# A change to a kernel

A Trainium2 kernel in Tile for eight cores. Each change is traced through the code before it is run; then its result is given, and at the end why.

## The reference

~~~python
import numpy as np
import jax
import jax.numpy as jnp
def _softmax(x, axis=-1):
    return jax.nn.softmax(x, axis=axis)
def _gelu(x):
    return jax.nn.gelu(x, approximate=True)
def _silu(x):
    return jax.nn.silu(x)
def _sigmoid(x):
    return jax.nn.sigmoid(x)
def _layernorm(x, axis=-1, eps=1e-05):
    m = jnp.mean(x, axis=axis, keepdims=True)
    v = jnp.var(x, axis=axis, keepdims=True)
    return (x - m) / jnp.sqrt(v + eps)
def _scatter_add(tgt, idx, src, axis=0):
    return tgt.at[idx].add(src)
def _segment_sum(src, seg, n):
    return jax.ops.segment_sum(src, seg, n)
kernel_name = 'mk_adaln_d1_jaxref_r4_969ac7'
def setup_float32(seed: int=0):
    np.random.seed(seed)
    _w = jnp.asarray
    def _L0_attn_setup():
        import jax, jax.numpy as jnp
        import numpy as np
        HIDDEN = 512
        NUM_HEADS = 16
        HEAD_DIM = HIDDEN // NUM_HEADS
        RANK = 64
        BATCH = 1
        SEQ = 512
        key = jax.random.key(0)
        k1, k2, k3, k4, k5 = jax.random.split(key, 5)
        s_in = 0.02
        return {'hidden_states': jax.random.normal(k1, (BATCH, SEQ, HIDDEN), jnp.float32), 'Wq': jax.random.normal(k2, (RANK, HIDDEN), jnp.float32) * s_in, 'Wk': jax.random.normal(k3, (RANK, HIDDEN), jnp.float32) * s_in, 'Wv': jax.random.normal(k4, (HIDDEN, HIDDEN), jnp.float32) * s_in, 'Wo': jax.random.normal(k5, (HIDDEN, HIDDEN), jnp.float32) * s_in}
    _L0_attn_in = _L0_attn_setup()
    def _L0_ffn_setup():
        import math
        import jax, jax.numpy as jnp
        import numpy as np
        DIM = 512
        RANK = 8
        B, T = (4, 1024)
        def _orthogonal(key, n):
            a = jax.random.normal(key, (n, n), dtype=jnp.float32)
            q, r = jnp.linalg.qr(a)
            q = q * jnp.sign(jnp.diagonal(r))[None, :]
            return q
        key = jax.random.key(0)
        kx, kf = jax.random.split(key)
        x = jax.random.normal(kx, (B, T, DIM), dtype=jnp.float32)
        fkeys = jax.random.split(kf, RANK)
        factors = jnp.stack([_orthogonal(fkeys[r], DIM) * (r + 1) ** (-0.5) for r in range(RANK)])
        bias = jnp.zeros((DIM,), dtype=jnp.float32)
        return {'x': x, 'factors': factors, 'bias': bias}
    _L0_ffn_in = _L0_ffn_setup()
    _L0_c = _w((lambda *s: np.random.randn(*s).astype(np.float32) * 0.05)(4, 512))
    _L0_wmod = _w((lambda *s: np.random.randn(*s).astype(np.float32) * 0.05)(512, 6 * 512) * 512 ** (-0.5))
    _d = {'L0_attn_hidden_states': _L0_attn_in['hidden_states'], 'L0_attn_Wq': _L0_attn_in['Wq'], 'L0_attn_Wk': _L0_attn_in['Wk'], 'L0_attn_Wv': _L0_attn_in['Wv'], 'L0_attn_Wo': _L0_attn_in['Wo'], 'L0_ffn_factors': _L0_ffn_in['factors'], 'L0_ffn_bias': _L0_ffn_in['bias'], 'L0_c': _L0_c, 'L0_wmod': _L0_wmod}
    _x0 = _d['L0_attn_hidden_states']
    _d['L0_attn_hidden_states'] = jax.random.normal(jax.random.fold_in(jax.random.key(0), 1), (4, 1024, 512), dtype=_x0.dtype)
    del _x0
    return _d
def reference_float32(L0_attn_hidden_states, L0_attn_Wq, L0_attn_Wk, L0_attn_Wv, L0_attn_Wo, L0_ffn_factors, L0_ffn_bias, L0_c, L0_wmod):
    def _L0_attn_ref(hidden_states, Wq, Wk, Wv, Wo):
        import jax, jax.numpy as jnp
        import numpy as np
        HIDDEN = 512
        NUM_HEADS = 16
        HEAD_DIM = HIDDEN // NUM_HEADS
        RANK = 64
        BATCH = 1
        SEQ = 512
        b, s, _ = hidden_states.shape
        qf = hidden_states @ Wq.T
        kf = hidden_states @ Wk.T
        head_f = jnp.ones((NUM_HEADS, RANK), hidden_states.dtype)
        scores = jnp.einsum('hr,bir,bjr->bhij', head_f, qf, kf)
        attn = jax.nn.softmax(scores.astype(jnp.float32), axis=-1).astype(hidden_states.dtype)
        v = (hidden_states @ Wv.T).reshape(b, s, NUM_HEADS, HEAD_DIM).transpose(0, 2, 1, 3)
        out = jnp.einsum('bhij,bhjd->bhid', attn, v)
        out = out.transpose(0, 2, 1, 3).reshape(b, s, HIDDEN)
        return out @ Wo.T
    def _L0_ffn_ref(x, factors, bias):
        import math
        import jax, jax.numpy as jnp
        import numpy as np
        DIM = 512
        RANK = 8
        B, T = (4, 1024)
        def _orthogonal(key, n):
            a = jax.random.normal(key, (n, n), dtype=jnp.float32)
            q, r = jnp.linalg.qr(a)
            q = q * jnp.sign(jnp.diagonal(r))[None, :]
            return q
        rank = factors.shape[0]
        mixed = jnp.einsum('btd,rde->bte', x, factors)
        mixed = mixed / math.sqrt(rank) + bias
        return mixed
    x = L0_attn_hidden_states
    mod = (_silu(L0_c) @ L0_wmod).reshape(L0_c.shape[0], 6, 1, -1)
    sa, ca, ga, sb, cb, gb = (mod[:, 0], mod[:, 1], mod[:, 2], mod[:, 3], mod[:, 4], mod[:, 5])
    ga = (2 * (ga >= 0) - 1) * jnp.maximum(jnp.abs(ga), 0.25)
    gb = (2 * (gb >= 0) - 1) * jnp.maximum(jnp.abs(gb), 0.25)
    h = _layernorm(x, axis=-1) * (1 + ca) + sa
    x = x + ga * _L0_attn_ref(h, L0_attn_Wq, L0_attn_Wk, L0_attn_Wv, L0_attn_Wo)
    h = _layernorm(x, axis=-1) * (1 + cb) + sb
    x = x + gb * _L0_ffn_ref(h, L0_ffn_factors, L0_ffn_bias)
    return x
_drawn_inputs = setup_float32
def setup_float32(seed=0):
    import zlib
    import numpy as np
    out = dict(_drawn_inputs(seed))
    spreads = {'L0_ffn_bias': (0.0, 0.877)}
    factors = {'L0_attn_Wq': 7.96, 'L0_attn_Wk': 7.449, 'L0_attn_Wv': 7.243, 'L0_attn_Wo': 7.234}
    for name, (base, spread) in spreads.items():
        noise = np.random.default_rng([zlib.crc32(name.encode()), seed]).standard_normal(out[name].shape)
        drawn = base * np.exp(spread * noise) if base else spread * noise
        out[name] = jnp.asarray(drawn.astype(out[name].dtype))
    for name, factor in factors.items():
        out[name] = (out[name] * factor).astype(out[name].dtype)
    return out
def setup_inputs():
    return {k: jnp.asarray(v).astype(jnp.bfloat16) for k, v in setup_float32(0).items()}
def reference(**inputs):
    out = reference_float32(**{k: v.astype(jnp.float32) for k, v in inputs.items()})
    return jax.tree.map(lambda v: v.astype(jnp.bfloat16), out)
~~~

## The kernel

This version passes the check below.

~~~python
from concourse import bass, mybir
from concourse.libnrt import (
    PhysicalAddress,
    get_dma_mask_from_physical,
    logical_to_physical_core_id,
)
from concourse.kernels.custom_comms.operand import DstId, remote_transfer
from concourse.masks import make_identity
F32 = mybir.dt.float32
BF16 = mybir.dt.bfloat16
F16 = mybir.dt.float16
ALU = mybir.AluOpType
ACTF = mybir.ActivationFunctionType
ET = mybir.EngineType
AX = mybir.AxisListType
P = 128
D = 512
EPS = 1e-5
MAX_SCALE = 64.0
def input_shard_spec():
    cores = ("core_a", "core_b", "hbm")
    return {
        "L0_attn_hidden_states": (("core_a", "core_b"), "hbm", None),
        "L0_attn_Wo": (("core_b", "hbm"), None),
        "L0_ffn_factors": (None, ("core_b", "hbm"), None),
        "L0_wmod": (None, cores),
    }
class Route:
    def __init__(self, arm):
        self.arm = arm
        self.rank = arm.logical % 8
        self.first = arm.logical - self.rank
    def phys(self, rank):
        return logical_to_physical_core_id(self.first + rank, self.arm.node_id_4)
    def mask(self, rank):
        return get_dma_mask_from_physical(self.arm.pa.phys, self.phys(rank))
    def mask_between(self, src, dst):
        return get_dma_mask_from_physical(self.phys(src), self.phys(dst))
    def dst(self, rank):
        pa = PhysicalAddress.from_phys(self.phys(rank))
        return DstId(rid=pa.rid, pnc=pa.pnc)
    def die_masks(self):
        first = self.rank - self.rank % 4
        taken, res = 0, {}
        for k in sorted(
            range(first, first + 4), key=lambda k: (bin(self.mask(k)).count("1"), k)
        ):
            free = self.mask(k) & ~taken
            mine = [e for e in range(16) if free >> e & 1][:4]
            assert len(mine) == 4
            res[k] = sum(1 << e for e in mine)
            taken |= res[k]
        return res
def split(mask, n):
    engines = [e for e in range(16) if mask >> e & 1]
    return [sum(1 << e for e in engines[k::n]) for k in range(n)]
def arms(tc, engines):
    for arm in tc.SwitchCoreId(engines, n=256):
        yield Route(arm)
def kernel(tc, ins, outs):
    nc = tc.nc
    with (
        tc.sbuf_pool(name="const", bufs=1) as cp,
        tc.sbuf_pool(name="work", bufs=2) as wp,
        tc.psum_pool(name="ps", bufs=1) as pp,
        tc.manual_schedule(
            engines={ET.PE, ET.Activation, ET.DVE, ET.Pool, ET.SP}
        ),
    ):
        build(tc, nc, ins, outs[0], cp, wp, pp)
def build(tc, nc, ins, out, cp, wp, pp):
    def ps(tag, shape, dt, name):
        return pp.tile(shape, dt, name=name, tag=tag)
    def sb(shape, dt, name):
        return cp.tile(shape, dt, name=name)
    c_sb = sb([4, D], BF16, "c_sb")
    x_sb = sb([P, 4, D], BF16, "x_sb")
    wm_sb = sb([P, 4, 384], BF16, "wm_sb")
    wqk_sb = sb([P, D], BF16, "wqk_sb")
    wo_sb = sb([P, D], BF16, "wo_sb")
    wv_sb = sb([P, 4, D], BF16, "wv_sb")
    f_sb = sb([P, 8, D], BF16, "f_sb")
    bias_sb = sb([P, D], BF16, "bias_sb")
    x_in = ins["L0_attn_hidden_states"]
    nc.scalar.dma_start(out=c_sb[:], in_=ins["L0_c"][:, :])
    nc.sync.dma_start(out=x_sb[:, 0, :], in_=x_in[0, 0:P, :])
    nc.sync.dma_start(
        out=wm_sb[:], in_=ins["L0_wmod"][:, :].rearrange("(t p) c -> p t c", p=P)
    )
    for t in range(1, 4):
        nc.sync.dma_start(out=x_sb[:, t, :], in_=x_in[0, t * P : (t + 1) * P, :])
    nc.sync.dma_start(out=wqk_sb[0:64, :], in_=ins["L0_attn_Wq"][:, :])
    nc.sync.dma_start(out=wqk_sb[64:128, :], in_=ins["L0_attn_Wk"][:, :])
    nc.sync.dma_start(out=wo_sb[:], in_=ins["L0_attn_Wo"][:, :])
    for h in range(2):
        nc.sync.dma_start(
            out=wv_sb[:, :, h * 256 : (h + 1) * 256],
            in_=ins["L0_attn_Wv"][:, h * 256 : (h + 1) * 256].rearrange("(t p) d -> p t d", p=P),
        )
    id_b = sb([P, P], BF16, "id_b")
    id_h = sb([P, P], F16, "id_h")
    ones_row = sb([1, P], F16, "ones_row")
    ones_col = sb([P, 1], BF16, "ones_col")
    mhalf = sb([P, 4], F32, "mhalf")
    wake = sb([1, 1], F32, "wake")
    make_identity(nc, id_b[:])
    nc.vector.memset(wake[:], 0.0)
    nc.vector.memset(ones_row[:], 1.0)
    nc.vector.memset(ones_col[:], 1.0)
    nc.vector.memset(mhalf[:], -0.5)
    nc.scalar.activation(wake[:], wake[:], ACTF.Exp)
    nc.vector.tensor_copy(id_h[:], id_b[:])
    zeros = sb([P, D], BF16, "zeros")
    nc.vector.memset(zeros[:], 0.0)
    def spin(n):
        idle_ps = ps("x", [P, D], F32, "idle_ps")
        for _ in range(n):
            nc.tensor.matmul(idle_ps[:], lhsT=id_b[:], rhs=zeros[:], start=True, stop=True)
    def load_factors(lo, hi):
        nc.vector.memset(f_sb[0:1, lo:hi, 0:1], 0.0)
        for g in range(lo, hi, 2):
            nc.sync.dma_start(
                out=f_sb[:, g : g + 2, :],
                in_=ins["L0_ffn_factors"][g : g + 2, :, :].rearrange("r d e -> d r e"),
            )
    mrow = sb([1, 3072], F16, "mrow")
    grow = sb([8, 384], BF16, "grow")
    wvo = sb([P, 4, 4, P], BF16, "wvo")
    fsum = sb([P, 4, D], BF16, "fsum")
    ka = [sb([65, D], F16, f"ka{h}") for h in range(2)]
    vp = [sb([P, 4, D], BF16, f"vp{h}") for h in range(2)]
    recv = sb([P, 8, 4, D], BF16, "recv")
    qa = sb([65, D], F16, "qa")
    kb = sb([P, D], F16, "kb")
    q2 = sb([P, D], F16, "q2")
    for h in range(2):
        nc.vector.memset(ka[h][64:65, :], MAX_SCALE)
    shared = [mrow, grow, wvo, fsum, ka[1], kb, vp[1], recv]
    with tc.collective(
        replica_groups=[list(range(8))], shared_outs=[s[:] for s in shared], sems=20
    ) as cc:
        s_mod, s_g, s_f, s_k = cc.sems[0:4]
        s_wvo = cc.sems[4], cc.sems[19]
        s_v = cc.sems[5:8]
        s_o = cc.sems[8:18]
        s_l = cc.sems[18]
        spin(3)
        ct_ps = ps("r", [P, 4, 4], BF16, "ct_ps")
        for t in range(4):
            nc.tensor.transpose(
                ct_ps[:, t, :], c_sb[:, t * P : (t + 1) * P], id_b[0:4, 0:4]
            )
        ce = sb([P, 4, 4], F32, "ce")
        sct = sb([P, 4, 4, 2], BF16, "sct")
        nc.scalar.activation(ce[:], ct_ps[:], ACTF.Exp, scale=-1.0)
        st = sb([P, 4, 6], F32, "st")
        ag = sb([P, 4, 2], F32, "ag")
        rstd = sb([P, 4], F32, "rstd")
        ve = sb([P, 4], F32, "ve")
        xn = sb([P, 4, D], F16, "xn")
        xt = sb([P, 4, D], F16, "xt")
        def stats(t):
            nc.vector.bn_stats(st[:, t, :], x_sb[:, t, :])
            nc.vector.bn_aggr(ag[:, t, :], st[:, t, :])
        def rsq(sl):
            nc.vector.tensor_scalar_add(ve[:, sl], ag[:, sl, 1], EPS)
            nc.gpsimd.tensor_tensor(
                out=rstd[:, sl], in0=ve[:, sl], in1=mhalf[:, sl], op=ALU.pow
            )
        def norm(t):
            nc.vector.tensor_scalar(
                out=xn[:, t, :], in0=x_sb[:, t, :], scalar1=ag[:, t, 0:1],
                scalar2=rstd[:, t : t + 1], op0=ALU.subtract, op1=ALU.mult,
            )
        def xpose(t, tag, eng):
            tp = ps(tag, [P, 4, P], F16, f"tp{t}")
            for dt in range(4):
                nc.tensor.transpose(tp[:, dt, :], xn[:, t, dt * P : (dt + 1) * P], id_h[:])
            o = xt[:, :, t * P : (t + 1) * P]
            if eng is nc.scalar:
                nc.scalar.copy(o, tp[:])
            else:
                nc.vector.tensor_copy(o, tp[:])
        stats(0)
        nc.vector.tensor_scalar_add(ce[:], ce[:], 1.0)
        nc.vector.reciprocal(ce[:], ce[:])
        for k in range(2):
            nc.vector.tensor_tensor(out=sct[:, :, :, k], in0=ct_ps[:], in1=ce[:], op=ALU.mult)
        spin(2)
        m_ps = ps("y", [8, 384], F32, "m_ps")
        for t in range(4):
            nc.tensor.matmul(
                m_ps[:], lhsT=sct[:, t, :, :].rearrange("p b k -> p (b k)"),
                rhs=wm_sb[:, t, :], start=t == 0, stop=t == 3,
            )
        spin(2)
        nc.vector.bn_stats(st[:, 1, :], x_sb[:, 1, :])
        nc.vector.bn_stats(st[:, 2, :], x_sb[:, 2, :])
        nc.vector.bn_aggr(ag[:, 1, :], st[:, 1, :])
        rsq(slice(0, 2))
        load_factors(0, 4)
        nc.vector.bn_stats(st[:, 3, :], x_sb[:, 3, :])
        nc.vector.bn_aggr(ag[:, 2, :], st[:, 2, :])
        mv = sb([8, 384], F16, "mv")
        mg = sb([8, 384], BF16, "mg")
        nc.scalar.copy(mv[:], m_ps[:])
        nc.scalar.copy(mg[:], m_ps[:])
        for src, dst, sem, to in (
            (mv, mrow, s_mod, "R S c -> S () (R c)"), (mg, grow, s_g, "R S c -> S R c")
        ):
            inc = cc.remote_dma_broadcast_einops(
                dst[:], src[:], remote_sem=sem, rearrange=to
            )
            cc.wait_inc(sem, inc, acquire=[dst[:]])
        nc.vector.bn_aggr(ag[:, 3, :], st[:, 3, :])
        rsq(slice(2, 4))
        wot = sb([P, 4, P], BF16, "wot")
        wot_ps = ps("s", [P, 4, P], BF16, "wot_ps")
        for ft in range(4):
            nc.tensor.transpose(wot_ps[:, ft, :], wo_sb[:, ft * P : (ft + 1) * P], id_b[:])
        nc.scalar.copy(wot[:], wot_ps[:])
        wqkt = sb([P, 4, P], BF16, "wqkt")
        wq_ps = ps("r", [P, 4, P], BF16, "wq_ps")
        for t in range(4):
            nc.tensor.transpose(wq_ps[:, t, :], wqk_sb[:, t * P : (t + 1) * P], id_b[:])
        nc.scalar.copy(wqkt[:], wq_ps[:])
        norm(0)
        norm(1)
        def send(pairs, local=None):
            for rt in arms(tc, [ET.Pool]):
                for to, src, dsts, sem in pairs:
                    if to == "die":
                        masks = rt.die_masks().items()
                    else:
                        peer = rt.rank ^ 1
                        masks = [(peer, m) for m in split(rt.mask(peer), len(dsts))]
                        assert sum(bin(m).count("1") for _, m in masks) == 16
                    cc.remote_dma_fused(
                        [
                            remote_transfer(
                                dst_ids=[rt.dst(k)], dma_engine_mask=m, remote_sem=sem.sem,
                                src=src, dst=dsts[n % len(dsts)](rt),
                            )
                            for n, (k, m) in enumerate(masks)
                        ],
                        local_sem=local,
                    )
        wvo_my = sb([P, 4, P], BF16, "wvo_my")
        def fuse(h, tag):
            w_ps = ps(tag, [P, 2, P], F32, f"wvo_ps{h}")
            for k in range(2):
                dt = h * 2 + k
                for ft in range(4):
                    nc.tensor.matmul(
                        w_ps[:, k, :], lhsT=wv_sb[:, ft, dt * P : (dt + 1) * P],
                        rhs=wot[:, ft, :], start=ft == 0, stop=ft == 3,
                    )
            dts = slice(h * 2, h * 2 + 2)
            nc.scalar.copy(wvo_my[:, dts, :], w_ps[:])
            send([("die", wvo_my[:, dts, :], [lambda rt: wvo[:, rt.rank % 4, dts, :]], s_wvo[h])], s_l)
            cc.wait_inc(s_wvo[h], 16, acquire=[wvo[:, :, dts, :]])
        one = ones_row[0:1, 0:1]
        mc_ps = ps("r", [P, 4, 4], F32, "mc_ps")
        def columns(k, ch, row, unit):
            for t in range(4):
                o = ch * D + t * P
                nc.tensor.matmul(
                    mc_ps[:, k, t : t + 1], lhsT=row[0:1, o : o + P], rhs=unit,
                    start=True, stop=True,
                )
        fuse(0, "y")
        xpose(0, "t", nc.scalar)
        norm(2)
        norm(3)
        load_factors(4, 8)
        fuse(1, "s")
        columns(0, 1, mrow, one)
        columns(1, 0, mrow, one)
        xpose(1, "o", nc.scalar)
        mcol = sb([P, 4, 4], F32, "mcol")
        msh = sb([P, 4], F16, "msh")
        nc.vector.tensor_scalar_add(mcol[:, 0, :], mc_ps[:, 0, :], 1.0)
        nc.vector.tensor_copy(msh[:], mc_ps[:, 1, :])
        nc.vector.tensor_copy(mcol[:, 1, :], mc_ps[:, 1, :])
        wqm = sb([P, 4, P], F16, "wqm")
        for t in range(4):
            nc.vector.tensor_scalar(
                out=wqm[:, t, :], in0=wqkt[:, t, :], scalar1=mcol[:, 0, t : t + 1],
                scalar2=None, op0=ALU.mult,
            )
        qb_ps = ps("s", [P, 1], F32, "qb_ps")
        for t in range(4):
            nc.tensor.matmul(
                qb_ps[:], lhsT=wqkt[:, t, :], rhs=msh[:, t : t + 1], start=t == 0, stop=t == 3
            )
        qb = sb([P, 1], F32, "qb")
        nc.vector.tensor_copy(qb[:], qb_ps[:])
        xpose(2, "x", nc.vector)
        xpose(3, "t", nc.scalar)
        gs = sb([8, 384], BF16, "gs")
        ga = sb([8, 384], BF16, "ga")
        qk_ps = [ps(tag, [P, 256], F32, f"qk_ps{tag}") for tag in ("o", "y")]
        def queries(h):
            for dt in range(4):
                nc.tensor.matmul(
                    qk_ps[h][:], lhsT=wqm[:, dt, :], rhs=xt[:, dt, h * 256 : (h + 1) * 256],
                    start=dt == 0, stop=dt == 3,
                )
        queries(0)
        columns(2, 4, mrow, one)
        columns(3, 3, mrow, one)
        queries(1)
        ht = sb([P, 4, D], F16, "ht")
        def mod(dt):
            nc.vector.tensor_scalar(
                out=ht[:, dt, :], in0=xt[:, dt, :], scalar1=mcol[:, 0, dt : dt + 1],
                scalar2=mcol[:, 1, dt : dt + 1], op0=ALU.mult, op1=ALU.add,
            )
        g_bc = [sb([P, D], BF16, f"g_bc{k}") for k in range(2)]
        def evac_act(dst, lo, h, to=0):
            nc.scalar.activation(
                dst[to : to + 64, h * 256 : (h + 1) * 256], qk_ps[h][lo : lo + 64, :], ACTF.Identity,
                bias=qb[lo : lo + 64, :],
            )
        def evac_dve(dst, lo, h):
            nc.vector.tensor_scalar(
                out=dst[0:64, h * 256 : (h + 1) * 256], in0=qk_ps[h][lo : lo + 64, :],
                scalar1=qb[lo : lo + 64, :], scalar2=None, op0=ALU.add,
            )
        def mod_act(dt):
            nc.scalar.activation(
                ht[:, dt, :], xt[:, dt, :], ACTF.Identity, bias=mcol[:, 1, dt : dt + 1],
                scale=mcol[:, 0, dt : dt + 1],
            )
        def gate_rows(k, ch):
            first = ch * D // 384
            cut = 384 * (first + 1) - ch * D
            nc.sync.dma_start(
                out=g_bc[k][:, 0:cut],
                in_=ga[first : first + 1, 384 - cut :].unsqueeze(1).to_broadcast([1, P, cut]),
            )
            nc.sync.dma_start(
                out=g_bc[k][:, cut:],
                in_=ga[first + 1 : first + 2, 0 : D - cut].unsqueeze(1).to_broadcast([1, P, D - cut]),
            )
        nc.vector.tensor_scalar(
            out=gs[:], in0=grow[:], scalar1=0.0, scalar2=-0.5, op0=ALU.is_ge, op1=ALU.add
        )
        nc.vector.tensor_tensor(out=ga[:], in0=grow[:], in1=gs[:], op=ALU.mult)
        f_my = sb([P, D], BF16, "f_my")
        f4 = sb([P, 4, D], F16, "f4")
        f2 = sb([P, 2, D], F16, "f2")
        def add(out_ap, a, b, eng=nc.vector):
            eng.tensor_tensor(out=out_ap, in0=a, in1=b, op=ALU.add)
        add(f4[:, 0, :], f_sb[:, 0, :], f_sb[:, 2, :], nc.gpsimd)
        add(f4[:, 1, :], f_sb[:, 1, :], f_sb[:, 3, :], nc.gpsimd)
        evac_act(ka[0], 64, 0)
        mod(0)
        mod_act(1)
        mod(2)
        nc.vector.tensor_scalar(
            out=ga[:], in0=ga[:], scalar1=0.125, scalar2=4.0, op0=ALU.max, op1=ALU.mult
        )
        evac_dve(ka[0], 64, 1)
        nc.vector.tensor_tensor(out=ga[:], in0=ga[:], in1=gs[:], op=ALU.mult)
        evac_act(qa, 0, 0)
        evac_act(q2, 0, 0, 64)
        mod_act(3)
        gate_rows(0, 2)
        send(
            [
                (
                    "peer", ka[0][0:64, :],
                    [lambda rt: ka[1][0:64, :], lambda rt: kb[64:128, :]], s_k,
                ),
            ]
        )
        cc.wait_inc(s_k, 16, acquire=[ka[1][0:64, :], kb[64:128, :]])
        nc.vector.memset(bias_sb[0:1, 0:1], 0.0)
        nc.sync.dma_start(
            out=bias_sb[:], in_=ins["L0_ffn_bias"][:].unsqueeze(0).to_broadcast([P, D])
        )
        gate_rows(1, 5)
        evac_act(qa, 0, 1)
        evac_act(q2, 0, 1, 64)
        cbsb = sb([P, 4, P], F16, "cbsb")
        def cb_rows():
            nc.gpsimd.tensor_scalar(
                out=cbsb[:, :, 0:64], in0=mcol[:, 2, :].unsqueeze(2).to_broadcast([P, 4, 64]),
                scalar1=1.0 / D, scalar2=None, op0=ALU.mult,
            )
            nc.gpsimd.tensor_copy(
                cbsb[:, :, 64:128], mcol[:, 3, :].unsqueeze(2).to_broadcast([P, 4, 64])
            )
        add(f4[:, 2:4, :], f4[:, 0:2, :], f_sb[:, 4:6, :])
        for k, plus in ((2, 1.0), (3, 0.0)):
            nc.vector.tensor_scalar(
                out=mcol[:, k, :], in0=mc_ps[:, k, :], scalar1=plus, scalar2=8.0 ** -0.5,
                op0=ALU.add, op1=ALU.mult,
            )
        add(f2[:], f4[:, 2:4, :], f_sb[:, 6:8, :])
        add(f_my[:], f2[:, 0, :], f2[:, 1, :], nc.gpsimd)
        v_t = {}
        def project(t, dts=range(4)):
            if t not in v_t:
                v_t[t] = ps("txyr"[t], [P, 4, P], F32, f"v_ps{t}")
            for dt in dts:
                nc.tensor.matmul(
                    v_t[t][:], lhsT=ht[:, dt, t * P : (t + 1) * P], rhs=wvo[:, :, dt, :],
                    start=dt == 0, stop=dt == 3,
                )
        def values(t):
            if t not in v_t:
                project(t)
            nc.vector.tensor_tensor(
                out=vp[0][:, t, :], in0=v_t[t][:].rearrange("p a b -> p (a b)"), in1=g_bc[0][:],
                op=ALU.mult,
            )
        def send_values(lo, hi, sem):
            send([("peer", vp[0][:, lo:hi, :], [lambda rt: vp[1][:, lo:hi, :]], sem)], s_l)
            cc.wait_inc(sem, 16, acquire=[vp[1][:, lo:hi, :]])
        s_t = {}
        nms, pts, o_t, r_t, x2s, x2bs, rs2s, h2s = {}, {}, {}, {}, {}, {}, {}, {}
        def scores(i):
            s_ps = ps("sttt"[i], [P, 2, D], F32, f"s_ps{i}")
            for h, (q, k, rows) in enumerate(
                ((qa, ka[0], slice(0, 64)), (q2, kb, slice(64, 128)))
            ):
                nc.tensor.matmul(
                    s_ps[:, h, :], lhsT=q[rows, i * P : (i + 1) * P], rhs=k[rows, :],
                    start=True, stop=True,
                )
            s_t[i] = s_ps
        def row_max(i):
            nm = nms[i] = wp.tile([P, 1], BF16, name="nm")
            nc.vector.tensor_reduce(
                out=nm[:], in_=s_t[i][:], axis=AX.XY, op=ALU.max, negate=True
            )
        def shift(i):
            rows = ps("oyox"[i], [P, P], F32, f"shift_ps{i}")
            nc.tensor.matmul(
                rows[:], lhsT=nms[i][:].to_broadcast([P, P]), rhs=id_b[:], start=True, stop=True
            )
            nc.scalar.mul(qa[64:65, i * P : (i + 1) * P], rows[0:1, :], 1.0 / MAX_SCALE)
        t_t, rinvs = {}, {}
        def probs(i, jts=range(8), tag="s"):
            if i not in pts:
                pts[i] = wp.tile([P, 8, P], BF16, name="pt")
            t_ps = ps(tag, [P, len(jts), P], F32, f"t_ps{i}_{jts[0]}")
            t_t.update({(i, jt): (t_ps, k) for k, jt in enumerate(jts)})
            for k, jt in enumerate(jts):
                nc.tensor.matmul(
                    t_ps[:, k, :], lhsT=ka[jt // 4][:, (jt % 4) * P : (jt % 4 + 1) * P],
                    rhs=qa[:, i * P : (i + 1) * P], start=True, stop=True,
                )
        def exps(i, jts=range(8)):
            lo, hi = jts[0], jts[-1] + 1
            t_ps, k = t_t[i, lo]
            nc.scalar.activation(
                pts[i][:, lo:hi, :], t_ps[:, k : k + hi - lo, :], ACTF.Exp
            )
        sums = {}
        def row_sum(i):
            e = wp.tile([P, 2, D], BF16, name="e")
            sums[i] = wp.tile([P, 1], F32, name="rsum")[:]
            nc.scalar.activation(
                e[:], s_t[i][:], ACTF.Exp, bias=nms[i][:], accum_out=sums[i]
            )
        def row_sum_pe(i):
            r_ps = ps("yyx"[i], [P, 1], F32, f"r_ps{i}")
            for jt in range(8):
                nc.tensor.matmul(
                    r_ps[:], lhsT=pts[i][:, jt, :], rhs=ones_col[:], start=jt == 0, stop=jt == 7
                )
            sums[i] = r_ps[:]
        def row_inv(i):
            rinvs[i] = wp.tile([P, 1], F32, name="rinv")
            nc.vector.reciprocal(rinvs[i][:], sums[i])
        def attend(i, jts, cols=None):
            if (i, cols) not in o_t:
                tag = "oy"[cols] if i == 2 else "rs"[cols] if i == 3 else "xr"[i]
                o_t[i, cols] = ps(tag, [P, D], F32, f"o_ps{i}_{cols}")
            sl = slice(0, D) if cols is None else slice(cols * 256, cols * 256 + 256)
            for jt in jts:
                nc.tensor.matmul(
                    o_t[i, cols][:, sl], lhsT=pts[i][:, jt, :], rhs=vp[jt // 4][:, jt % 4, sl],
                    start=jt == 0, stop=jt == 7,
                )
        def resid(i, cols=None):
            sl = slice(0, D) if cols is None else slice(cols * 256, cols * 256 + 256)
            if i not in x2s:
                x2s[i] = wp.tile([P, D], F16, name="x2", bufs=3)
            nc.vector.scalar_tensor_tensor(
                out=x2s[i][:, sl], in0=o_t[i, cols][:, sl], scalar=rinvs[i][:],
                in1=x_sb[:, i, sl], op0=ALU.mult, op1=ALU.add,
            )
        st2s, ag2s = {}, {}
        def half_stats(i, h):
            if i not in st2s:
                st2s[i] = wp.tile([P, 2, 6], F32, name="st2")
            nc.vector.bn_stats(st2s[i][:, h, :], x2s[i][:, h * 256 : (h + 1) * 256])
        def full_stats(i):
            st2s[i] = wp.tile([P, 1, 6], F32, name="st1")
            nc.vector.bn_stats(st2s[i][:, 0, :], x2s[i][:])
        def add_eps(i):
            nc.vector.tensor_scalar_add(st2s[i][:, 0, 2:3], st2s[i][:, 0, 2:3], D * EPS)
        def aggregate(i):
            ag2s[i] = wp.tile([P, 2], F32, name="ag2")
            nc.vector.bn_aggr(ag2s[i][:], st2s[i][:])
        def inv_std(i):
            rs2s[i] = wp.tile([P, 1], F32, name="rs2")
            nc.gpsimd.tensor_tensor(
                out=rs2s[i][:], in0=ag2s[i][:, 1:2], in1=mhalf[:, 0:1], op=ALU.pow
            )
        def rest(i, cols=slice(0, D)):
            if i not in x2bs:
                x2bs[i] = wp.tile([P, D], F32, name="x2b", bufs=3)
            nc.gpsimd.tensor_tensor(
                out=x2bs[i][:, cols], in0=x2s[i][:, cols], in1=b1_bc[:, cols], op=ALU.add
            )
        t2s = {}
        def turn(i, dts=range(4), tag="x"):
            t2 = ps(tag, [P, 4, P], F16, f"t2_{i}_{dts[0]}")
            if i not in h2s:
                h2s[i] = wp.tile([P, 4, P], F16, name="h2")
            lo, hi = dts[0], dts[-1] + 1
            for dt in dts:
                nc.tensor.transpose(t2[:, dt, :], x2s[i][:, dt * P : (dt + 1) * P], id_h[:])
            t2s[i, lo] = t2
        def copy_turned(i, dts=range(4)):
            lo, hi = dts[0], dts[-1] + 1
            nc.scalar.copy(h2s[i][:, lo:hi, :], t2s[i, lo][:, lo:hi, :])
        outr = out[:, :, :].rearrange("b (h t p) d -> (b h) t p d", h=2, t=4)
        def mix(i, y, dts, cols=slice(0, D)):
            for dt in dts:
                nc.tensor.matmul(
                    y[:, cols], lhsT=h2s[i][:, dt, :], rhs=fc[:, dt, cols],
                    start=dt == 0, stop=dt == 3,
                )
        def finish(i, y, cols=slice(0, D)):
            nc.vector.scalar_tensor_tensor(
                out=recv[:, 0, i, cols], in0=y[:, cols], scalar=rs2s[i][:],
                in1=x2bs[i][:, cols], op0=ALU.mult, op1=ALU.add,
            )
        def gather(i, parts, local=None, after=None):
            for rt in arms(tc, [ET.Pool]):
                for cols, sems in parts if rt.rank else ():
                    sem = sems[rt.rank // 4 if len(sems) == 2 else 0]
                    cc.remote_dma_fused(
                        [
                            remote_transfer(
                                dst_ids=[rt.dst(0)], dma_engine_mask=rt.mask(0),
                                remote_sem=sem.sem, src=recv[:, 0, i, cols],
                                dst=recv[:, rt.rank, i, cols],
                            )
                        ],
                        local_sem=local,
                    )
                if after:
                    sem, many, srcs = after
                    n = 16 * many
                    if rt.rank:
                        srcs = srcs + [recv[:, 0, 2, :]]
                        n += bin(rt.mask(0)).count("1")
                    cc.wait_inc(sem, n, acquire_for_writing=srcs, block_collective=True)
        def store(pieces):
            for rt in arms(tc, [ET.Pool, ET.SP]):
                for i, cols, sem, lo, hi in () if rt.rank else pieces:
                    first = max(lo, 1)
                    n = sum(bin(rt.mask_between(s, 0)).count("1") for s in range(first, hi))
                    if n:
                        cc.wait_inc(sem, n, acquire=[recv[:, first:hi, i, cols]])
                    nc.sync.dma_start(
                        out=outr[lo:hi, i, :, cols].rearrange("r p d -> p r d"),
                        in_=recv[:, lo:hi, i, cols],
                    )
        full, left, right = slice(0, D), slice(0, 256), slice(256, D)
        fs = sb([P, 4, D], BF16, "fs")
        fr = sb([P, 4, D], F16, "fr")
        fc = sb([P, 4, D], BF16, "fc")
        cm = sb([P, D], F16, "cm")
        bb = sb([P, D], F32, "bb")
        b0 = sb([P, D], F32, "b0")
        b1_bc = sb([P, D], F32, "b1_bc")
        def gain(t):
            if t == 0:
                nc.scalar.mul(fs[:, t, :], fsum[:, t, :], mcol[:, 2, t : t + 1])
            else:
                nc.vector.tensor_scalar(
                    out=fs[:, t, :], in0=fsum[:, t, :], scalar1=mcol[:, 2, t : t + 1],
                    scalar2=None, op0=ALU.mult,
                )
        def centre():
            nc.vector.tensor_tensor(
                out=fr[:], in0=fs[:], in1=cm[:].unsqueeze(1).to_broadcast([P, 4, D]),
                op=ALU.subtract,
            )
        def gated(t):
            nc.vector.tensor_tensor(
                out=fc[:, t : t + 2, :], in0=fr[:, t : t + 2, :],
                in1=g_bc[1][:].unsqueeze(1).to_broadcast([P, 2, D]), op=ALU.mult,
            )
        send([("die", f_my[:], [lambda rt: fsum[:, rt.rank % 4, :]], s_f)], s_l)
        cc.wait_inc(s_f, 16, acquire=[fsum[:]])
        cb_rows()
        for dts in ((0,), (1,), (2,)):
            project(0, dts)
            project(1, dts)
        scores(0)
        row_max(0)
        project(0, (3,))
        project(1, (3,))
        values(0)
        project(2)
        project(3, (0, 1))
        shift(0)
        probs(0)
        for jts in (range(4), range(4, 8)):
            exps(0, jts)
        values(1)
        send_values(0, 2, s_v[0])
        project(3, (2, 3))
        scores(1)
        values(2)
        send_values(2, 3, s_v[1])
        row_max(1)
        attend(0, (0, 1, 2))
        row_sum_pe(0)
        row_inv(0)
        values(3)
        send_values(3, 4, s_v[2])
        attend(0, (4, 5))
        gain(0)
        gain(1)
        gain(2)
        gain(3)
        shift(1)
        cm_ps = ps("o", [P, D], F32, "cm_ps")
        for t in range(4):
            nc.tensor.matmul(
                cm_ps[:], lhsT=cbsb[:, t, :], rhs=fsum[:, t, :], start=t == 0, stop=t == 3
            )
        nc.scalar.copy(cm[0:64, :], cm_ps[0:64, :])
        nc.scalar.copy(cm[64:128, :], cm_ps[0:64, :])
        probs(1)
        exps(1)
        centre()
        attend(0, (6, 3, 7))
        nc.scalar.copy(bb[0:64, :], cm_ps[64:128, :])
        nc.scalar.copy(bb[64:128, :], cm_ps[64:128, :])
        nc.gpsimd.tensor_tensor(out=b0[:], in0=bb[:], in1=bias_sb[:], op=ALU.add)
        nc.gpsimd.tensor_tensor(out=b1_bc[:], in0=b0[:], in1=g_bc[1][:], op=ALU.mult)
        resid(0)
        scores(2)
        full_stats(0)
        row_max(2)
        attend(1, range(5))
        turn(0)
        copy_turned(0)
        add_eps(0)
        aggregate(0)
        inv_std(0)
        rest(0)
        row_sum_pe(1)
        row_inv(1)
        attend(1, (5,))
        gated(0)
        gated(2)
        shift(2)
        attend(1, (6, 7))
        probs(2)
        exps(2)
        resid(1)
        y_0 = ps("y", [P, D], F32, "y_0")
        mix(0, y_0, range(4))
        finish(0, y_0)
        gather(0, [(full, s_o[0:2])])
        scores(3)
        row_sum_pe(2)
        full_stats(1)
        row_inv(2)
        rest(1)
        attend(2, range(2), 0)
        turn(1, tag="r")
        copy_turned(1)
        add_eps(1)
        aggregate(1)
        inv_std(1)
        attend(2, range(2, 8), 0)
        row_max(3)
        resid(2, 0)
        rest(2, left)
        y_1 = ps("r", [P, D], F32, "y_1")
        mix(1, y_1, range(4))
        attend(2, range(3), 1)
        shift(3)
        finish(1, y_1)
        gather(1, [(full, s_o[2:4])])
        store(
            [
                (0, full, None, 0, 1), (0, full, s_o[0], 1, 4), (0, full, s_o[1], 4, 8),
                (1, full, None, 0, 1),
            ]
        )
        attend(2, range(3, 8), 1)
        turn(2, range(0, 2), "x")
        copy_turned(2, range(0, 2))
        resid(2, 1)
        rest(2, right)
        half_stats(2, 0)
        probs(3, range(4))
        exps(3, range(4))
        probs(3, range(4, 8), "o")
        turn(2, range(2, 4), "y")
        copy_turned(2, range(2, 4))
        exps(3, range(4, 8))
        half_stats(2, 1)
        add_eps(2)
        aggregate(2)
        inv_std(2)
        row_sum(3)
        y_2 = ps("x", [P, D], F32, "y_2")
        mix(2, y_2, range(4))
        attend(3, range(8), 0)
        finish(2, y_2)
        row_inv(3)
        resid(3, 0)
        gather(2, [(full, s_o[4:6])], s_l)
        store([(1, full, s_o[2], 1, 4), (1, full, s_o[3], 4, 8), (2, full, None, 0, 1)])
        rest(3, left)
        attend(3, range(8), 1)
        turn(3, range(0, 2))
        copy_turned(3, range(0, 2))
        half_stats(3, 0)
        resid(3, 1)
        rest(3, right)
        add_eps(3)
        half_stats(3, 1)
        aggregate(3)
        inv_std(3)
        y_l = ps("t", [P, D], F32, "y_l")
        y_r = ps("o", [P, D], F32, "y_r")
        turn(3, range(2, 4), "r")
        copy_turned(3, range(2, 4))
        mix(3, y_l[:], range(0, 2), left)
        mix(3, y_r[:], range(0, 2), right)
        mix(3, y_l[:], range(2, 4), left)
        mix(3, y_r[:], range(2, 4), right)
        finish(3, y_l[:], left)
        finish(3, y_r[:], right)
        gather(
            3, [(left, s_o[6:8]), (right, s_o[8:10])], after=(s_l, 6, [wvo_my[:], f_my[:], vp[0][:]])
        )
        store(
            [
                (2, full, s_o[4], 1, 4), (2, full, s_o[5], 4, 8), (3, full, None, 0, 1),
                (3, left, s_o[6], 1, 4), (3, left, s_o[7], 4, 8),
                (3, right, s_o[8], 1, 4), (3, right, s_o[9], 4, 8),
            ]
        )
~~~

## The check

Each version is built for the chip and then run in the instruction-level simulator with its race detector on. The run must end, and the outputs must be finite and agree with the reference within bounds. A version can fail by a data race, a semaphore race, a deadlock, NaN or inf, wrong values, a read of memory that it has not written, or a refusal by the build. The simulator fills memory that was never written with NaN and refuses most reads of bytes that still belong to an earlier tile. Tile gives a tile its slot at its first write; tiles of one tag take their slots in the order in which the code first writes them, while other ready work may be reordered; a deadlock over slots is found when the kernel is built.

## Change 1, to the kernel above

~~~diff
--- before.py
+++ after.py
@@ -347,7 +347,8 @@
             out=gs[:], in0=grow[:], scalar1=0.0, scalar2=-0.5, op0=ALU.is_ge, op1=ALU.add
         )
         nc.vector.tensor_tensor(out=ga[:], in0=grow[:], in1=gs[:], op=ALU.mult)
-        f_my = sb([P, D], BF16, "f_my")
+        f_my = sb([P, D], F16, "f_my")
+        f_gb = sb([P, D], BF16, "f_gb")
         f4 = sb([P, 4, D], F16, "f4")
         f2 = sb([P, 2, D], F16, "f2")
         def add(out_ap, a, b, eng=nc.vector):
@@ -376,11 +377,11 @@
             ]
         )
         cc.wait_inc(s_k, 16, acquire=[ka[1][0:64, :], kb[64:128, :]])
+        gate_rows(1, 5)
         nc.vector.memset(bias_sb[0:1, 0:1], 0.0)
         nc.sync.dma_start(
             out=bias_sb[:], in_=ins["L0_ffn_bias"][:].unsqueeze(0).to_broadcast([P, D])
         )
-        gate_rows(1, 5)
         evac_act(qa, 0, 1)
         evac_act(q2, 0, 1, 64)
         cbsb = sb([P, 4, P], F16, "cbsb")
@@ -576,11 +577,10 @@
                     )
         full, left, right = slice(0, D), slice(0, 256), slice(256, D)
         fs = sb([P, 4, D], BF16, "fs")
-        fr = sb([P, 4, D], F16, "fr")
         fc = sb([P, 4, D], BF16, "fc")
-        cm = sb([P, D], F16, "cm")
+        cm = sb([P, D], BF16, "cm")
         bb = sb([P, D], F32, "bb")
-        b0 = sb([P, D], F32, "b0")
+        bg = sb([P, D], F32, "bg")
         b1_bc = sb([P, D], F32, "b1_bc")
         def gain(t):
             if t == 0:
@@ -592,16 +592,9 @@
                 )
         def centre():
             nc.vector.tensor_tensor(
-                out=fr[:], in0=fs[:], in1=cm[:].unsqueeze(1).to_broadcast([P, 4, D]),
+                out=fc[:], in0=fs[:], in1=cm[:].unsqueeze(1).to_broadcast([P, 4, D]),
                 op=ALU.subtract,
             )
-        def gated(t):
-            nc.vector.tensor_tensor(
-                out=fc[:, t : t + 2, :], in0=fr[:, t : t + 2, :],
-                in1=g_bc[1][:].unsqueeze(1).to_broadcast([P, 2, D]), op=ALU.mult,
-            )
-        send([("die", f_my[:], [lambda rt: fsum[:, rt.rank % 4, :]], s_f)], s_l)
-        cc.wait_inc(s_f, 16, acquire=[fsum[:]])
         cb_rows()
         for dts in ((0,), (1,), (2,)):
             project(0, dts)
@@ -611,16 +604,20 @@
         project(0, (3,))
         project(1, (3,))
         values(0)
-        project(2)
+        project(2, (0, 1, 2))
+        shift(0)
+        project(2, (3,))
         project(3, (0, 1))
-        shift(0)
         probs(0)
         for jts in (range(4), range(4, 8)):
             exps(0, jts)
         values(1)
         send_values(0, 2, s_v[0])
+        nc.vector.tensor_tensor(out=f_gb[:], in0=f_my[:], in1=g_bc[1][:], op=ALU.mult)
+        send([("die", f_gb[:], [lambda rt: fsum[:, rt.rank % 4, :]], s_f)], s_l)
+        cc.wait_inc(s_f, 16, acquire=[fsum[:]])
+        scores(1)
         project(3, (2, 3))
-        scores(1)
         values(2)
         send_values(2, 3, s_v[1])
         row_max(1)
@@ -629,45 +626,44 @@
         row_inv(0)
         values(3)
         send_values(3, 4, s_v[2])
+        nc.gpsimd.tensor_tensor(out=bg[:], in0=bias_sb[:], in1=g_bc[1][:], op=ALU.mult)
         attend(0, (4, 5))
+        shift(1)
+        attend(0, (6,))
+        probs(1)
+        exps(1)
         gain(0)
         gain(1)
         gain(2)
         gain(3)
-        shift(1)
         cm_ps = ps("o", [P, D], F32, "cm_ps")
         for t in range(4):
             nc.tensor.matmul(
                 cm_ps[:], lhsT=cbsb[:, t, :], rhs=fsum[:, t, :], start=t == 0, stop=t == 3
             )
+        attend(0, (3, 7))
+        nc.scalar.copy(bb[0:64, :], cm_ps[64:128, :])
+        nc.scalar.copy(bb[64:128, :], cm_ps[64:128, :])
         nc.scalar.copy(cm[0:64, :], cm_ps[0:64, :])
         nc.scalar.copy(cm[64:128, :], cm_ps[0:64, :])
-        probs(1)
-        exps(1)
-        centre()
-        attend(0, (6, 3, 7))
-        nc.scalar.copy(bb[0:64, :], cm_ps[64:128, :])
-        nc.scalar.copy(bb[64:128, :], cm_ps[64:128, :])
-        nc.gpsimd.tensor_tensor(out=b0[:], in0=bb[:], in1=bias_sb[:], op=ALU.add)
-        nc.gpsimd.tensor_tensor(out=b1_bc[:], in0=b0[:], in1=g_bc[1][:], op=ALU.mult)
+        nc.gpsimd.tensor_tensor(out=b1_bc[:], in0=bb[:], in1=bg[:], op=ALU.add)
         resid(0)
         scores(2)
+        row_max(2)
         full_stats(0)
-        row_max(2)
-        attend(1, range(5))
+        attend(1, range(3))
         turn(0)
         copy_turned(0)
+        attend(1, range(3, 6))
+        shift(2)
         add_eps(0)
-        aggregate(0)
-        inv_std(0)
-        rest(0)
+        attend(1, (6, 7))
         row_sum_pe(1)
         row_inv(1)
-        attend(1, (5,))
-        gated(0)
-        gated(2)
-        shift(2)
-        attend(1, (6, 7))
+        aggregate(0)
+        rest(0)
+        inv_std(0)
+        centre()
         probs(2)
         exps(2)
         resid(1)
@@ -749,7 +745,7 @@
         finish(3, y_l[:], left)
         finish(3, y_r[:], right)
         gather(
-            3, [(left, s_o[6:8]), (right, s_o[8:10])], after=(s_l, 6, [wvo_my[:], f_my[:], vp[0][:]])
+            3, [(left, s_o[6:8]), (right, s_o[8:10])], after=(s_l, 6, [wvo_my[:], f_gb[:], vp[0][:]])
         )
         store(
             [
~~~

### Trace

1. The hunks, in order.
   - `f_my` becomes F16; new `f_gb` [P, D] BF16.
   - `gate_rows(1, 5)` goes ahead of the bias memset and DMA on SP (`g_bc[1]`, `ga`, `bias_sb`).
   - `fr` and `b0` go, `bg` [P, D] F32 comes, and `cm` becomes BF16.
   - `centre` writes `fc` straight from `fs - cm`; `gated` is removed; the early send of `f_my` on `s_f` is removed.
   - `project(2)` is split around `shift(0)` (tags y, o). `f_gb = f_my * g_bc[1]` is sent on `s_f`, local `s_l`. `scores(1)` (t) precedes `project(3, (2, 3))` (r).
   - `bg` is formed on Pool; `shift(1)`, `probs(1)` and `exps(1)` come before the gains and `cm_ps` (y, s, o). `b1_bc = bb + bg`. The `attend`, `aggregate`, `rest` and `inv_std` order is shuffled.
   - The final `after` list names `f_gb`.

2. Space and operands. `fr` (4096 bytes per partition) and `b0` (2048) leave; `f_gb` (1024) and `bg` (2048) arrive, so the total falls. `bg` and `b1_bc` on Pool read only SBUF: `bias_sb`, `g_bc[1]`, `bb`, `bg`. The Trainium skill bars GpSimd from PSUM, and neither instruction names PSUM. `f_gb` has two SBUF inputs on DVE, both starting at partition 0. `bb` and `cm` are still copied out of `cm_ps` by ScalarE.

3. Are the new reads written first? `f_my` is written by `add(f_my[:], f2[:, 0, :], f2[:, 1, :], nc.gpsimd)` before `f_gb` reads it. `g_bc[1]` is filled by two SP DMAs in `gate_rows(1, 5)`, which reads `ga` after its last write, `in0=ga[:], in1=gs[:], op=ALU.mult`, placed earlier. `bias_sb` is loaded before `bg`. All four channels of `fc` are written by `centre()` before `mix(0, ...)`. Tile makes those edges from the accesses, so none of them is unordered.

4. Can the moved PSUM tags form a cycle? In order of first write:
   - o: `shift_ps0`, `cm_ps`, `shift_ps2`. `cm_ps` needs the scalar `mul` of `shift(0)`, issued earlier. `shift_ps2` needs the four ScalarE copies out of `cm_ps`; they stand before `copy_turned(0)` on ScalarE and depend on PE work ahead of `attend(0, (3, 7))`.
   - t: `v_ps0`, `s_ps1`, `s_ps2`. `values(0)` precedes `scores(1)`; `row_max(1)` precedes `scores(2)`.
   - y: `v_ps2`, `r_ps0`, `shift_ps1`, `r_ps1`, `y_0`. Releases are `values(2)`, `row_inv(0)`, the `mul` of `shift(1)` and `row_inv(1)`, each written before the next claimant.
   - r: `v_ps3`, then `o_ps1`, released by `values(3)`.
   - x: `v_ps1`, `o_ps0`, `t2_0`, released by `values(1)` and `resid(0)`.
   - s: `s_ps0`, `t_ps0`, `t_ps1`, `t_ps2`, released by `row_max(0)`, `exps(0)`, `exps(1)`.

   Each release is reached without needing the later claimant, so no slot wait closes on itself.

5. Work pool, two slots. `pt` for i=2 takes the slot of i=0, whose last reader is `attend(0, (3, 7))`, before `probs(2)`. `nm` for i=2 takes that of i=0, whose reader is `shift(0)`. On DVE, `aggregate(0)` now follows `row_inv(1)`, which needs `row_sum_pe(1)`, which follows `shift(2)` on PE; that needs `row_max(2)`, earlier on DVE. The chain runs forward only.

6. Semaphores. `s_l` takes sends from `wvo` twice, `f_gb` once and `send_values` three times: six, and `after` waits 16 × 6 = 96 plus the last gather's share, with `f_gb` named instead of `f_my`. `s_f` still receives 4 senders × 4 engines = 16. Between cores, `f_gb` needs only local data and gates, so every core can send it without receiving `fsum` first.

7. What does `fsum` now mean on the receiver? Before, four cores of a die exchanged ungated `f_my`, and each receiver multiplied the 512 rows by its own `g_bc[1]`. Now each sender multiplies its 128 rows by the sender's gate. Is that gate the same on all four cores of a die?

8. The gate's batch. `sct[:, :, :, k]` with k = 0, 1 gives `m_ps` rows `(b k)`, so row 2b+k holds batch b. `"R S c -> S R c"` delivers row S from every sender R to rank S, so rank S holds the gates of batch S // 2. The input shard agrees: hidden states are split on axis 0 over `("core_a", "core_b")`, four batches, with `"hbm"` halving the sequence. The rank order core_a, core_b, hbm follows from `outr`'s `(b h)` and from `wmod`'s shard over all three being gathered as `(R c)`. Ranks 0, 1 carry batch 0; ranks 2, 3 carry batch 1.

9. The factors' exchange. The shard is `(None, ("core_b", "hbm"), None)`, so rank % 4 picks the 128 rows of d. `die_masks` sends to `first` … `first + 3`, ranks 0 to 3. First trip: rank 0 puts its block, gated by batch 0, into `fsum[:, 0, :]` on ranks 0–3. Middle: rank 2 puts its block, gated by batch 1, into `fsum[:, 2, :]` on ranks 0–3. Last: rank 3 likewise into slot 3. So rank 0, of batch 0, holds blocks 0, 1 under its own gate and blocks 2, 3 under batch 1's. Ranks 2, 3 have the mirror fault, and so does the other die with batches 2 and 3.

10. Could the gates be so alike that this hides? `c` is 0.05 × normal, so silu is about 0.025; `wmod` entries are about 0.0022; 512 terms sum to about 0.001. The clamp makes every gate +0.25 or −0.25, the sign alone coming from each batch's own random row of `c`. Two batches disagree on about half of the 512 columns. No later line undoes it: `centre` applies no gate, and `cm` and `bb` come from the same mixed `fsum`, while `bg` uses the receiver's own gate.

11. Size. The mixed FFN value has a spread of about sqrt(2.72 / 8) ≈ 0.58 for unit input. In disagreeing columns half the d rows flip sign: error about 2 × 0.25 × 0.58 × 0.71 ≈ 0.2, against outputs of order one, on every core. Rounding is far smaller than this.

12. Is any hang or race met first? Steps 3 to 6 found none. The F16 `f_my`, the BF16 `cm` and the direct `centre` alter only rounding. The forecast is a run that ends with finite outputs and disagrees with the reference, since the gate is applied before an exchange that crosses two batches. That fault is certain on every schedule.

Verdict before the run: it gives wrong values (chance of passing: 4 in 100).

### Result

The version gave wrong values.

~~~text
AssertionError: relative error 5.180053e-02 > 2e-2
assert 0.051800529400745324 < 0.02
~~~

## Trying a fix

Step 9 found it: `fsum` mixes blocks gated by two batches. The message's 5.180053e-02 against 2e-2 is that sign error. A repair has to send `f_my` ungated and multiply all four blocks by the receiver's own `g_bc[1]` before both `gain` and `cm_ps`.

~~~diff
--- before.py
+++ after.py
@@ -348,6 +348,5 @@
         )
         nc.vector.tensor_tensor(out=ga[:], in0=grow[:], in1=gs[:], op=ALU.mult)
-        f_my = sb([P, D], F16, "f_my")
-        f_gb = sb([P, D], BF16, "f_gb")
+        f_my = sb([P, D], BF16, "f_my")
         f4 = sb([P, 4, D], F16, "f4")
         f2 = sb([P, 2, D], F16, "f2")
@@ -577,4 +576,5 @@
                     )
         full, left, right = slice(0, D), slice(0, 256), slice(256, D)
+        fg = sb([P, 4, D], BF16, "fg")
         fs = sb([P, 4, D], BF16, "fs")
         fc = sb([P, 4, D], BF16, "fc")
@@ -585,8 +585,8 @@
         def gain(t):
             if t == 0:
-                nc.scalar.mul(fs[:, t, :], fsum[:, t, :], mcol[:, 2, t : t + 1])
+                nc.scalar.mul(fs[:, t, :], fg[:, t, :], mcol[:, 2, t : t + 1])
             else:
                 nc.vector.tensor_scalar(
-                    out=fs[:, t, :], in0=fsum[:, t, :], scalar1=mcol[:, 2, t : t + 1],
+                    out=fs[:, t, :], in0=fg[:, t, :], scalar1=mcol[:, 2, t : t + 1],
                     scalar2=None, op0=ALU.mult,
                 )
@@ -614,6 +614,5 @@
         values(1)
         send_values(0, 2, s_v[0])
-        nc.vector.tensor_tensor(out=f_gb[:], in0=f_my[:], in1=g_bc[1][:], op=ALU.mult)
-        send([("die", f_gb[:], [lambda rt: fsum[:, rt.rank % 4, :]], s_f)], s_l)
+        send([("die", f_my[:], [lambda rt: fsum[:, rt.rank % 4, :]], s_f)], s_l)
         cc.wait_inc(s_f, 16, acquire=[fsum[:]])
         scores(1)
@@ -633,4 +632,8 @@
         probs(1)
         exps(1)
+        nc.vector.tensor_tensor(
+            out=fg[:], in0=fsum[:], in1=g_bc[1][:].unsqueeze(1).to_broadcast([P, 4, D]),
+            op=ALU.mult,
+        )
         gain(0)
         gain(1)
@@ -640,5 +643,5 @@
         for t in range(4):
             nc.tensor.matmul(
-                cm_ps[:], lhsT=cbsb[:, t, :], rhs=fsum[:, t, :], start=t == 0, stop=t == 3
+                cm_ps[:], lhsT=cbsb[:, t, :], rhs=fg[:, t, :], start=t == 0, stop=t == 3
             )
         attend(0, (3, 7))
@@ -746,5 +749,5 @@
         finish(3, y_r[:], right)
         gather(
-            3, [(left, s_o[6:8]), (right, s_o[8:10])], after=(s_l, 6, [wvo_my[:], f_gb[:], vp[0][:]])
+            3, [(left, s_o[6:8]), (right, s_o[8:10])], after=(s_l, 6, [wvo_my[:], f_my[:], vp[0][:]])
         )
         store(
~~~

Each receiver gates every block with its own batch, so `fs`, `cm` and `bb` match `bg` again. A gate of plus or minus 0.25 adds no BF16 rounding. The counts on `s_f` and `s_l` stay 16 and six sends. `fg` costs 4096 bytes per partition, `f_gb` returns 1024. DVE reaches the product without needing `cm_ps`. The main risk is a second fault behind the wrong values. Chance of passing: 90 in 100.

The patched version passed the check.

The run confirms that gating on the receiver removes the wrong values; it did not test the hunks singly, and the patched version was not run on a chip. The patch cures the fault. It gives up the F16 `f_my` and the sender's gate: DVE now multiplies 2048 elements per partition instead of 512. The late send stays, though ungated `f_my` could leave earlier, at its old place. The words "has to" before the patch are too strict in one point: the receiver's gate need not come before `gain` and `cm_ps`. It could also follow the centring, as `gated` did, with the whole of `bb` plus `bias_sb` multiplied by `g_bc[1]`, as in the kernel above.

## Why change 1 failed

A gate may be moved from the receivers' side of an exchange to the sender's, where one block goes to all of them, only if every receiver uses that same gate. This comes from the code: the gate goes by batch, two ranks each, while the exchange spans a die of four. Before the change, ungated `f_my` travelled and `gated` used the receiver's own `g_bc[1]`. A chip would compute the same wrong product, since the code fixes the arithmetic (not run).

The trace in hindsight. The forecast was right. Steps 7 to 9 decided it, by asking whose gate each block carries, and step 10 showed that the gates differ.

Step 6 is false in "plus the last gather's share": the gather that carries `s_l` is `gather(2, [(full, s_o[4:6])], s_l)`, while the last one, `gather(3, ...)`, passes no local semaphore. The base of 96 stands.

Step 11's "outputs of order one" is only a rough scale. Wv and Wo give about 3.28 × 3.27 × 0.25 ≈ 2.7 for attention if the softmax is nearly one-hot, so outputs are near 2.9. Its 0.2 recounts correctly for the disagreeing columns. Over all columns, about half of which disagree, it is about 0.15, and 0.15 / 2.9 is about 0.05, close to the reported 5.18e-02.

The builds settle the slot doubts of steps 4 and 5, and the runs settle the doubts of step 6 for the simulator only: the failing version reached the comparison, and the patched version passed with the same order of sends and PSUM tags.

To carry over. When a per-core factor is moved from the receiver's side of an exchange to the sender's, map each sender and receiver to the index that the factor depends on (here rank // 2 for the gate, against a die of four ranks) and check that they agree.
